# Building the residual part of the output (x plus x2) inside the time-mix phase, without a scratch tensor for x2

A Trainium2 kernel in raw Bass, reviewed for correctness before it was run.

## The reference

~~~python
import numpy as np
import jax
import jax.numpy as jnp
def _softmax(x, axis=-1):
    return jax.nn.softmax(x, axis=axis)
def _gelu(x):
    return jax.nn.gelu(x, approximate=True)
def _silu(x):
    return jax.nn.silu(x)
def _sigmoid(x):
    return jax.nn.sigmoid(x)
def _layernorm(x, axis=-1, eps=1e-05):
    m = jnp.mean(x, axis=axis, keepdims=True)
    v = jnp.var(x, axis=axis, keepdims=True)
    return (x - m) / jnp.sqrt(v + eps)
def _scatter_add(tgt, idx, src, axis=0):
    return tgt.at[idx].add(src)
def _segment_sum(src, seg, n):
    return jax.ops.segment_sum(src, seg, n)
kernel_name = 'mk_prb_d1_jaxref_r4_c1c510'
def setup_inputs(seed: int=0):
    np.random.seed(seed)
    _w = jnp.asarray
    def _L0_attn_setup():
        import jax, jax.numpy as jnp
        import numpy as np
        EPS = 1e-12
        def _ln(x, g, b):
            m = x.mean(-1, keepdims=True)
            v = x.var(-1, keepdims=True)
            return (x - m) / jnp.sqrt(v + EPS) * g + b
        def _shift(x):
            return jnp.pad(x[:, :-1], ((0, 0), (1, 0), (0, 0)))
        key = jax.random.key(seed)
        ks = jax.random.split(key, 20)
        B, T, H = (4, 512, 512)
        I = 4 * H
        f32 = jnp.float32
        def gamma(k):
            return 1.0 + 0.1 * jax.random.normal(k, (H,), f32)
        def beta(k):
            return 0.1 * jax.random.normal(k, (H,), f32)
        def w(k, i, o):
            return 0.02 * jax.random.normal(k, (i, o), f32)
        return {'x': jax.random.normal(ks[0], (B, T, H), f32), 'ln1_g': gamma(ks[1]), 'ln1_b': beta(ks[2]), 'ln2_g': gamma(ks[3]), 'ln2_b': beta(ks[4]), 'tm_g': gamma(ks[5]), 'tm_b': beta(ks[6]), 'time_decay': -(0.2 + jax.random.uniform(ks[7], (H,), f32)), 'time_first': jax.random.uniform(ks[8], (H,), f32), 'Wk': w(ks[9], H, H), 'Wv': w(ks[10], H, H), 'Wr': w(ks[11], H, H), 'Wo': w(ks[12], H, H), 'bo': jnp.zeros((H,), f32), 'cm_g': gamma(ks[13]), 'cm_b': beta(ks[14]), 'Wck': w(ks[15], H, I), 'Wcv': w(ks[16], I, H), 'Wcr': w(ks[17], H, H)}
    _L0_attn_in = _L0_attn_setup()
    def _L0_ffn_setup():
        import jax, jax.numpy as jnp
        import numpy as np
        B, S, HID = (2, 512, 512)
        NUM_HEADS = 16
        HEAD_DIM = HID // NUM_HEADS
        NUM_EXPERTS = 8
        TOP_K = 2
        INTER = 1024
        EPS = 1e-05
        def _rmsnorm(x, w, eps=EPS):
            return x * jax.lax.rsqrt(jnp.mean(x * x, axis=-1, keepdims=True) + eps) * w
        def _moe(x_flat, Wr, Wg, Wu, Wd):
            T = x_flat.shape[0]
            logits = x_flat @ Wr.T
            top_logits, top_idx = jax.lax.top_k(logits, TOP_K)
            probs = jax.nn.softmax(top_logits, axis=-1)
            cw = jnp.zeros((T, NUM_EXPERTS), x_flat.dtype)
            cw = cw.at[jnp.arange(T)[:, None], top_idx].add(probs)
            hg = jnp.einsum('eih,th->eti', Wg, x_flat)
            hu = jnp.einsum('eih,th->eti', Wu, x_flat)
            y = jnp.einsum('ehi,eti->eth', Wd, jax.nn.silu(hg) * hu)
            return jnp.einsum('eth,te->th', y, cw)
        key = jax.random.key(seed)
        ks = jax.random.split(key, 12)
        sd_h = 1.0 / np.sqrt(HID)
        sd_i = 1.0 / np.sqrt(INTER)
        return {'x': jax.random.normal(ks[0], (B, S, HID), jnp.float32), 'Wq': jax.random.normal(ks[1], (HID, HID), jnp.float32) * sd_h, 'Wk': jax.random.normal(ks[2], (HID, HID), jnp.float32) * sd_h, 'Wv': jax.random.normal(ks[3], (HID, HID), jnp.float32) * sd_h, 'Wo': jax.random.normal(ks[4], (HID, HID), jnp.float32) * sd_h, 'w_ln1': jnp.ones((HID,), jnp.float32), 'w_ln2': jnp.ones((HID,), jnp.float32), 'Wr': jax.random.normal(ks[5], (NUM_EXPERTS, HID), jnp.float32) * sd_h, 'Wg': jax.random.normal(ks[6], (NUM_EXPERTS, INTER, HID), jnp.float32) * sd_h, 'Wu': jax.random.normal(ks[7], (NUM_EXPERTS, INTER, HID), jnp.float32) * sd_h, 'Wd': jax.random.normal(ks[8], (NUM_EXPERTS, HID, INTER), jnp.float32) * sd_i}
    _L0_ffn_in = _L0_ffn_setup()
    _d = {'L0_attn_x': _L0_attn_in['x'], 'L0_attn_ln1_g': _L0_attn_in['ln1_g'], 'L0_attn_ln1_b': _L0_attn_in['ln1_b'], 'L0_attn_ln2_g': _L0_attn_in['ln2_g'], 'L0_attn_ln2_b': _L0_attn_in['ln2_b'], 'L0_attn_tm_g': _L0_attn_in['tm_g'], 'L0_attn_tm_b': _L0_attn_in['tm_b'], 'L0_attn_time_decay': _L0_attn_in['time_decay'], 'L0_attn_time_first': _L0_attn_in['time_first'], 'L0_attn_Wk': _L0_attn_in['Wk'], 'L0_attn_Wv': _L0_attn_in['Wv'], 'L0_attn_Wr': _L0_attn_in['Wr'], 'L0_attn_Wo': _L0_attn_in['Wo'], 'L0_attn_bo': _L0_attn_in['bo'], 'L0_attn_cm_g': _L0_attn_in['cm_g'], 'L0_attn_cm_b': _L0_attn_in['cm_b'], 'L0_attn_Wck': _L0_attn_in['Wck'], 'L0_attn_Wcv': _L0_attn_in['Wcv'], 'L0_attn_Wcr': _L0_attn_in['Wcr'], 'L0_ffn_Wq': _L0_ffn_in['Wq'], 'L0_ffn_Wk': _L0_ffn_in['Wk'], 'L0_ffn_Wv': _L0_ffn_in['Wv'], 'L0_ffn_Wo': _L0_ffn_in['Wo'], 'L0_ffn_w_ln1': _L0_ffn_in['w_ln1'], 'L0_ffn_w_ln2': _L0_ffn_in['w_ln2'], 'L0_ffn_Wr': _L0_ffn_in['Wr'], 'L0_ffn_Wg': _L0_ffn_in['Wg'], 'L0_ffn_Wu': _L0_ffn_in['Wu'], 'L0_ffn_Wd': _L0_ffn_in['Wd']}
    _x0 = _d['L0_attn_x']
    _d['L0_attn_x'] = jax.random.normal(jax.random.fold_in(jax.random.key(seed), 1), (4, 512, 512), dtype=_x0.dtype)
    del _x0
    return _d
def reference(L0_attn_x, L0_attn_ln1_g, L0_attn_ln1_b, L0_attn_ln2_g, L0_attn_ln2_b, L0_attn_tm_g, L0_attn_tm_b, L0_attn_time_decay, L0_attn_time_first, L0_attn_Wk, L0_attn_Wv, L0_attn_Wr, L0_attn_Wo, L0_attn_bo, L0_attn_cm_g, L0_attn_cm_b, L0_attn_Wck, L0_attn_Wcv, L0_attn_Wcr, L0_ffn_Wq, L0_ffn_Wk, L0_ffn_Wv, L0_ffn_Wo, L0_ffn_w_ln1, L0_ffn_w_ln2, L0_ffn_Wr, L0_ffn_Wg, L0_ffn_Wu, L0_ffn_Wd):
    def _L0_attn_ref(x, ln1_g, ln1_b, ln2_g, ln2_b, tm_g, tm_b, time_decay, time_first, Wk, Wv, Wr, Wo, bo, cm_g, cm_b, Wck, Wcv, Wcr):
        import jax, jax.numpy as jnp
        import numpy as np
        EPS = 1e-12
        def _ln(x, g, b):
            m = x.mean(-1, keepdims=True)
            v = x.var(-1, keepdims=True)
            return (x - m) / jnp.sqrt(v + EPS) * g + b
        def _shift(x):
            return jnp.pad(x[:, :-1], ((0, 0), (1, 0), (0, 0)))
        B, T, H = x.shape
        x1 = _ln(x, ln1_g, ln1_b)
        xln = _ln(x1, tm_g, tm_b)
        xs = _shift(xln)
        mix = xln * time_first + xs * (1.0 - time_first)
        v = xln @ Wv
        r = jax.nn.sigmoid(mix @ Wr)
        dec = jnp.exp(time_decay[None, :] * (T - 1 - jnp.arange(T))[:, None])
        vmix = jnp.einsum('bth,th->bh', v, dec)[:, None, :]
        time_out = r * (vmix @ Wo + bo)
        x2 = x + time_out
        xc = _ln(_ln(x2, ln2_g, ln2_b), cm_g, cm_b)
        xcs = _shift(xc)
        kc = jnp.square(jax.nn.relu(xcs @ Wck))
        vc = kc @ Wcv
        rc = jax.nn.sigmoid(xc @ Wcr)
        return x2 + rc * vc
    def _L0_ffn_ref(x, Wq, Wk, Wv, Wo, w_ln1, w_ln2, Wr, Wg, Wu, Wd):
        import jax, jax.numpy as jnp
        import numpy as np
        B, S, HID = (2, 512, 512)
        NUM_HEADS = 16
        HEAD_DIM = HID // NUM_HEADS
        NUM_EXPERTS = 8
        TOP_K = 2
        INTER = 1024
        EPS = 1e-05
        def _rmsnorm(x, w, eps=EPS):
            return x * jax.lax.rsqrt(jnp.mean(x * x, axis=-1, keepdims=True) + eps) * w
        def _moe(x_flat, Wr, Wg, Wu, Wd):
            T = x_flat.shape[0]
            logits = x_flat @ Wr.T
            top_logits, top_idx = jax.lax.top_k(logits, TOP_K)
            probs = jax.nn.softmax(top_logits, axis=-1)
            cw = jnp.zeros((T, NUM_EXPERTS), x_flat.dtype)
            cw = cw.at[jnp.arange(T)[:, None], top_idx].add(probs)
            hg = jnp.einsum('eih,th->eti', Wg, x_flat)
            hu = jnp.einsum('eih,th->eti', Wu, x_flat)
            y = jnp.einsum('ehi,eti->eth', Wd, jax.nn.silu(hg) * hu)
            return jnp.einsum('eth,te->th', y, cw)
        b, s, hid = x.shape
        residual = x
        xn = _rmsnorm(x, w_ln1)
        q = (xn @ Wq.T).reshape(b, s, NUM_HEADS, HEAD_DIM)
        k = (xn @ Wk.T).reshape(b, s, NUM_HEADS, HEAD_DIM)
        v = (xn @ Wv.T).reshape(b, s, NUM_HEADS, HEAD_DIM)
        scale = 1.0 / np.sqrt(HEAD_DIM)
        attn = jnp.einsum('bqhd,bkhd->bhqk', q, k) * scale
        causal = jnp.tril(jnp.ones((s, s), bool))
        attn = jnp.where(causal[None, None], attn, -jnp.inf)
        attn = jax.nn.softmax(attn, axis=-1)
        h = jnp.einsum('bhqk,bkhd->bqhd', attn, v).reshape(b, s, hid)
        x = residual + h @ Wo.T
        residual = x
        xn = _rmsnorm(x, w_ln2)
        moe_out = _moe(xn.reshape(-1, hid), Wr, Wg, Wu, Wd).reshape(b, s, hid)
        return residual + moe_out
    x = L0_attn_x
    xn = _layernorm(x, axis=-1)
    x = x + _L0_attn_ref(xn, L0_attn_ln1_g, L0_attn_ln1_b, L0_attn_ln2_g, L0_attn_ln2_b, L0_attn_tm_g, L0_attn_tm_b, L0_attn_time_decay, L0_attn_time_first, L0_attn_Wk, L0_attn_Wv, L0_attn_Wr, L0_attn_Wo, L0_attn_bo, L0_attn_cm_g, L0_attn_cm_b, L0_attn_Wck, L0_attn_Wcv, L0_attn_Wcr) + _L0_ffn_ref(xn, L0_ffn_Wq, L0_ffn_Wk, L0_ffn_Wv, L0_ffn_Wo, L0_ffn_w_ln1, L0_ffn_w_ln2, L0_ffn_Wr, L0_ffn_Wg, L0_ffn_Wu, L0_ffn_Wd)
    return x
_drawn_inputs = setup_inputs
def setup_inputs(seed=0):
    import zlib
    import numpy as np
    out = dict(_drawn_inputs(seed))
    spreads = {'L0_attn_bo': (0.0, 0.494), 'L0_ffn_w_ln1': (1.0, 0.6), 'L0_ffn_w_ln2': (1.0, 0.6)}
    factors = {'L0_attn_ln1_g': 8.0,
     'L0_attn_ln1_b': 6.775,
     'L0_attn_ln2_g': 8.0,
     'L0_attn_ln2_b': 8.0,
     'L0_attn_tm_g': 8.0,
     'L0_attn_tm_b': 5.715,
     'L0_attn_time_decay': 4.97,
     'L0_attn_time_first': 8.0,
     'L0_attn_Wr': 6.826,
     'L0_attn_cm_g': 8.0,
     'L0_attn_cm_b': 8.0,
     'L0_attn_Wcr': 6.846}
    for name, (base, spread) in spreads.items():
        noise = np.random.default_rng([zlib.crc32(name.encode()), seed]).standard_normal(out[name].shape)
        drawn = base * np.exp(spread * noise) if base else spread * noise
        out[name] = jnp.asarray(drawn.astype(out[name].dtype))
    for name, factor in factors.items():
        out[name] = (out[name] * factor).astype(out[name].dtype)
    return out
~~~

## The kernel before

This version passed the check below.

Parts that the change does not touch are left out, as marked.

~~~python
from contextlib import ExitStack
import concourse.bass as bass
from concourse import mybir
F32 = mybir.dt.float32
F32R = mybir.dt.float32r
BF16 = mybir.dt.bfloat16
ALU = mybir.AluOpType
ACT = mybir.ActivationFunctionType
AX = mybir.AxisListType
P = 128
B, S, H = 4, 512, 512
TT = S // P
HC = H // P
HEADS, HD = 16, 32
E = 8
I_CM = 2048
I_MOE = 1024
CH = 256
CK = CH // P
CHUNKS_E = I_MOE // CH
T_ALL = B * TT
TILE = 256
TP = TILE // P
UNITS = (2 * B * S - E) // P + E
WIDES = 16
NARROWS = UNITS - TP * WIDES
TILES = WIDES + NARROWS
TURN_SUBS = 2 * TP + 1
MAX_UNITS = B * S // P
ROUTE = 2 * TT * E + 2 * TT
TOKENS = B * S
SUBS = (NARROWS + 1) * TURN_SUBS
I32 = mybir.dt.int32
NEG = -1.0e30
LN_EPS = 1e-5
LN12_EPS = 1e-12
RMS_EPS = 1e-5
QK_SCALE = HD ** -0.5
# ... lines 39 to 44 left out
def time_mix_phase(nc, psum, ident, d):
    MOMENTS, AFFINE = 2 * TT + 2, 2 * TT
    STATS_A = 3 * MOMENTS + AFFINE
    STATS_C = 2 * MOMENTS + AFFINE
    signals = []
    with ExitStack() as ctx:
        def sb(name, shape, dt=F32):
            return ctx.enter_context(nc.sbuf_tensor("tm_" + name, shape, dt))
        def sem(name):
            signals.append(nc.alloc_semaphore(name="tm_" + name))
            return signals[-1]
        with ExitStack() as shared:
            w_stage = shared.enter_context(nc.sbuf_tensor("tm_w_stage", [P, 3, HC * H], F32))
# ... lines 58 to 71 left out
        x_in = sb("x_in", [P, TT, H])
        xn = sb("xn", [P, TT, H])
        t1 = sb("t1", [P, TT, H])
        xT = sb("xT", [P, HC, S + 2])
# ... lines 76 to 79 left out
        m_lo = sb("m_lo", [P, HC, S], F32R)
        x2 = sb("x2", [P, TT, H])
        xc_hi = sb("xc_hi", [P, HC, S], F32R)
        xc_lo = sb("xc_lo", [P, HC, S], F32R)
        vmix = sb("vmix", [P, HC])
        A, C = 0, 1
# ... lines 86 to 110 left out
        v_done = sem("v_done")
        vmix_step = sem("vmix_step")
        r_done = sem("r_done")
        r_ready = sem("r_ready")
        res_loaded = sem("res_loaded")
        x2_step = sem("x2_step")
        xc_hi_ready = sem("xc_hi_ready")
        xc_lo_ready = sem("xc_lo_ready")
        rc_done = sem("rc_done")
        rc_ready = sem("rc_ready")
        xn_out = sem("xn_out")
        x2_out = sem("x2_out")
        xc_out = sem("xc_out")
        rc_out = sem("rc_out")
        N_CONST = 6
        CONSTS = HC + 2
        R = TT + 1
        tokens = "(j p) h -> p j h"
        block = ctx.enter_context(nc.Block())
        @block.sync
        def _(sp):
            def load_x(b):
                sp.dma_start(x_in[:, :, :], d["x"][b].rearrange(tokens, p=P)).then_inc(x_loaded, 16)
            def xn_rows_out(b):
                sp.wait_ge(xn_ready, b * TT + TT)
                sp.dma_start(d["xn"][b].rearrange(tokens, p=P), xn[:, :, :]).then_inc(xn_out, 16)
            def xc_halves_out(b):
                sp.wait_ge(xc_hi_ready, b * HC + HC)
                sp.dma_start(d["xc_hi"][b], xc_hi[:, :, :].bitcast(F32)).then_inc(xc_out, 16)
                sp.wait_ge(xc_lo_ready, b * HC + HC)
                sp.dma_start(d["xc_lo"][b], xc_lo[:, :, :].bitcast(F32)).then_inc(xc_out, 16)
            def sequence(b, before, more, more2):
                sp.wait_ge(xn_out, b * 16 + 16)
                sp.dma_start(xn_res[:, :, :], d["xn"][b].rearrange(tokens, p=P)).then_inc(res_loaded, 16)
                if more:
                    xn_rows_out(b + 1)
                if more2:
                    load_x(b + 2)
                sp.wait_ge(x2_step, b * 2 * TT + 2 * TT)
                sp.dma_start(d["x2"][b].rearrange(tokens, p=P), x2[:, :, :]).then_inc(x2_out, 16)
                if before:
                    xc_halves_out(b - 1)
            load_x(0)
            sp.dma_start(vecs[:, :, :], d["vecs"]).then_inc(const_in, 16)
            for n in range(4):
                sp.dma_start(rows[:, n, :], d["rows"][n:n + 1, :].partition_broadcast(P)).then_inc(const_in, 16)
            sp.dma_start(bo_row[:, :], d["rows"][4:5, :]).then_inc(const_in, 16)
            for n in range(3):
                sp.dma_start(w_stage[:, n, :], d["w_tm"][n]).then_inc(w_in, 16)
            sp.dma_start(wo[:, :, :], d["w_tm"][3].rearrange("p (k n) -> p k n", k=HC)).then_inc(res_loaded, 16)
            xn_rows_out(0)
            load_x(1)
            sp.wait_ge(res_loaded, 16)
            sp.wait_ge(consts_ready, CONSTS)
            sp.wait_ge(w_lo_ready, 3)
            sequence(0, False, True, True)
            with sp.Fori(1, B - 2) as b:
                sequence(b, True, True, True)
            sequence(B - 2, True, True, False)
            sequence(B - 1, True, False, False)
            xc_halves_out(B - 1)
            sp.wait_ge(w_in, 16 * 3)
            sp.wait_ge(xn_out, 16 * B)
            sp.wait_ge(x2_out, 16 * B)
            sp.wait_ge(xc_out, 32 * (B + 1))
            sp.wait_ge(rc_out, 16 * (B + TT))
        @block.gpsimd
        def _(pool):
            pool.iota(steps_left[:, :], [[-1, S]], base=S - 1, channel_multiplier=0,
                      allow_small_or_imprecise_dtypes=True).then_inc(steps_ready, 1)
            pool.memset(minus_half[:, :], -0.5).then_inc(steps_ready, 1)
            pool.wait_ge(steps_ready, 2)
            def inverse_root(chain, at):
                pool.wait_ge(stat[chain], at + 2 * TT + 1)
                pool.tensor_tensor(rstd[:, chain, :], var_eps[:, chain, :], minus_half[:, :],
                                   ALU.pow).then_inc(rstd_ready[chain], 1)
            def low(dst, src, hi, hi_ready, first, step, ready):
                for c in range(HC):
                    pool.wait_ge(hi_ready, first + step * (c + 1))
                    pool.tensor_tensor(dst[:, c, :], src(c), hi[:, c, :].bitcast(F32), ALU.subtract).then_inc(ready, 1)
            def low_x(b):
                low(x_lo, lambda c: xT[:, c, 1:S + 1], x_hi, x_split, b * 2 * HC, 2, x_lo_ready)
            def low_mix(b):
                low(m_lo, lambda c: mix[:, c, :], m_hi, m_hi_ready, b * HC, 1, m_lo_ready)
            def low_xc(b, xcT):
                low(xc_lo, lambda c: xcT[:, c, :], xc_hi, xc_hi_ready, b * HC, 1, xc_lo_ready)
            def sequence(b, before, more):
                if before:
                    inverse_root(C, (b - 1) * STATS_C)
                if more:
                    inverse_root(A, (b + 1) * STATS_A)
                if before:
                    inverse_root(C, (b - 1) * STATS_C + MOMENTS + AFFINE)
                if more:
                    inverse_root(A, (b + 1) * STATS_A + MOMENTS)
                    inverse_root(A, (b + 1) * STATS_A + 2 * MOMENTS + AFFINE)
                if before:
                    low_xc(b - 1, xcT)
                if more:
                    low_x(b + 1)
                    low_mix(b + 1)
            inverse_root(A, 0)
            inverse_root(A, MOMENTS)
            inverse_root(A, 2 * MOMENTS + AFFINE)
            low_x(0)
            low_mix(0)
            sequence(0, False, True)
            with pool.Fori(1, B - 1) as b:
                sequence(b, True, True)
            sequence(B - 1, True, False)
            inverse_root(C, (B - 1) * STATS_C)
            inverse_root(C, (B - 1) * STATS_C + MOMENTS + AFFINE)
            low_xc(B - 1, mix)
        @block.scalar
        def _(act):
            def normed(dst, src, chain, at, ready):
                act.wait_ge(stat[chain], at + MOMENTS)
                for j in range(TT):
                    act.activation(dst[:, j, :], src[:, j, :], ACT.Identity, bias=nmr[:, chain, j:j + 1],
                                   scale=rstd[:, chain, j:j + 1]).then_inc(ready, 1)
            def norm_x(b):
                normed(xn, x_in, A, b * STATS_A, xn_ready)
            def norm_x1(b):
                normed(t1, t1, A, b * STATS_A + 2 * MOMENTS + AFFINE, norm_ready[A])
            def norm_x2(b):
                normed(t2, t2, C, b * STATS_C + MOMENTS + AFFINE, norm_ready[C])
# ... lines 237 to 251 left out
            def high_mix(b):
                for c in range(HC):
                    act.wait_ge(mix_step, b * 2 * HC + 2 * c + 2)
                    act.activation(m_hi[:, c, :], mix[:, c, :], ACT.Copy).then_inc(m_hi_ready, 1)
            def gate_r(b, before):
                if before:
                    act.wait_ge(x2_out, b * 16)
                for j in range(TT):
                    act.wait_ge(r_done, b * R + j + 1)
                    act.activation(x2[:, j, :], psum[HC + j][:, :], ACT.Sigmoid).then_inc(r_ready, 1)
            def gate_rc(b, rc, last=False):
                for j in range(TT):
                    act.wait_ge(rc_done, b * TT + j + 1)
                    act.activation(rc[:, j, :], psum[HC + j][:, :], ACT.Sigmoid).then_inc(rc_ready, 1)
                    if last:
                        act.wait_ge(rc_ready, b * TT + TT + j + 1)
                        act.dma_start(d["rc"][b][j * P:(j + 1) * P, :], rc[:, j, :]).then_inc(rc_out, 16)
                if not last:
                    act.wait_ge(rc_ready, b * TT + 2 * TT)
                    act.dma_start(d["rc"][b].rearrange(tokens, p=P), rc[:, :, :]).then_inc(rc_out, 16)
            def sequence(b, before, more):
                if more:
                    norm_x(b + 1)
                if before:
                    norm_x2(b - 1)
                gate_r(b, before)
                if before:
                    split_xc(b - 1, xcT)
                if more:
                    norm_x1(b + 1)
                    split_x(b + 1)
                    high_mix(b + 1)
                if before:
                    gate_rc(b - 1, xcT)
            norm_x(0)
# ... lines 287 to 306 left out
        def _(dve):
# ... lines 308 to 321 left out
            def affine_norm(chain, dst, src, row_g, row_b, at):
# ... lines 323 to 329 left out
                dve.wait_ge(stat[chain], at + 2 * TT)
            def first_moments_x(b, before):
                dve.wait_ge(x_loaded, b * 16 + 16)
                if before:
# ... lines 334 to 350 left out
            def mixed(b):
                for c in range(HC):
# ... lines 353 to 356 left out
                    dve.scalar_tensor_tensor(mix[:, c, :], xT[:, c, 0:S], one_minus_tf[:, c:c + 1], mix[:, c, :],
                                             ALU.mult, ALU.add).then_inc(mix_step, 1)
            def time_sums(b, before):
                for m in range(HC):
                    dve.wait_ge(v_done, b * HC + m + 1)
# ... lines 362 to 370 left out
            def residual(b):
                dve.wait_ge(r_done, b * R + R)
                for j in range(TT):
                    dve.wait_ge(r_ready, b * TT + j + 1)
                    dve.tensor_tensor(x2[:, j, :], x2[:, j, :], psum[0][:, :], ALU.mult).then_inc(x2_step, 1)
                dve.wait_ge(res_loaded, b * 16 + 32)
                for j in range(TT):
                    dve.wait_ge(x2_step, b * 2 * TT + j + 1)
                    dve.tensor_tensor(x2[:, j, :], x2[:, j, :], xn_res[:, j, :], ALU.add).then_inc(x2_step, 1)
                dve.wait_ge(x2_step, b * 2 * TT + 2 * TT)
            def sequence(b, before, more, more2):
                if more:
                    scales(A, (b + 1) * STATS_A, (b + 1) * 3)
# ... lines 384 to 427 left out
        def _(pe):
# ... lines 429 to 460 left out
            def time_row(b):
# ... lines 462 to 464 left out
                pe.matmul(psum[0][:, :], lhsT=ones_row[:, :], rhs=bo_row[:, :], start=False,
                          stop=True).then_inc(r_done, 1)
            def rc(b):
                pe.wait_ge(xc_lo_ready, b * HC + HC)
                by_token(2, xc_hi, xc_lo, rc_done)
            def sequence(b, before, more):
                if before:
                    v(b)
# ... lines 473 to 478 left out
                if more:
                    pe.wait_ge(x2_step, b * 2 * TT + TT)
                    turn_x(b + 1)
                if before:
# ... lines 483 to 499 left out
class Router:
    MEMBER, SLOTS, DONE = 1, 38 + E, 50 + E
    MASKS, CONSTS = 5, 10
    def __init__(self, nc, ctx, routing):
        def sb(nm, shape, dt=F32):
            return ctx.enter_context(nc.sbuf_tensor("rt_" + nm, shape, dt))
# ... lines 506 to 553 left out
    def use(self, ctx, rank_bank, total_bank, raw):
        def sem(nm):
            return ctx.enter_context(self.nc.semaphore("rt_" + nm))
# ... lines 557 to 705 left out
def heads_phase(nc, psum, ident, causal, routing, first_tile, route, d):
    N = B * HEADS
    LAG = 5
    SLOTS = 8
    SET = 4
    PAIRS = HEADS // 2
    PAIR = 2 * HD
    V_SLOTS = 3
    O_SLOTS = 6
    RAW = 6
    STACK = 3 * HD
    DEEP = 4
    CHUNKS = I_CM // (DEEP * P)
    STEPS = N + LAG + 2
    FIRST_PROJ = HEADS + LAG + 1
    V_HI_COLS, V_HI_STEP, V_HI_TILE = 7 * HD, 4 * HD, 3 * HD
    V_LO_COLS, V_LO_STEP, V_LO_TILE = 3 * HD, 2 * HD, HD
    S_PARTS = (((3, 0),), ((2, 0), (0, 3 * P)), ((1, 0),))
    T_PARTS = (((0, 0),), ((3, 0), (1, P)), ((2, 0),))
    T_COLS = (512, 512, 256)
    T_AT = {0: 0, 3: S, 1: S + P, 2: 2 * S}
    PT_COLS = sum(T_COLS)
# ... lines 728 to 740 left out
    def step_of(k):
# ... lines 742 to 744 left out
        return STEPS
    order, fresh, slices = [], [], []
    def lay_out():
        placed = 0
        for m in range(DEEP):
            slices.append(("up", 0, 0, m))
        for n in range(B * CHUNKS):
            b, c = divmod(n, CHUNKS)
            downs = [("down", b, c, m) for m in range(DEEP)]
            block = []
            for m in range(DEEP):
                block.append(("up", b, c, m))
                here = len(order) + len(block)
                if m < DEEP - 1 and placed < B and step_of(here) >= HEADS * placed + FIRST_PROJ:
                    cut = m + 1
                    for i in range(cut):
                        mine = [("proj", placed, 0, q) for q in range(DEEP) if q * cut // DEEP == i]
                        fresh.append([len(slices) + q for q in range(len(mine))])
                        slices.extend(mine)
                    for i in range(DEEP):
                        block.append(("proj", placed, 0, i))
                        fresh.append([])
                    rest = DEEP - cut
# ... lines 768 to 776 left out
            for m in range(DEEP):
                block.append(downs[m])
                if n + 1 < B * CHUNKS:
                    fresh.append([len(slices)])
                    slices.append(("up", *divmod(n + 1, CHUNKS), m))
                else:
                    fresh.append([])
            order.extend(block)
        assert placed == B and len(fresh) == len(order) == B * 2 * DEEP * CHUNKS + B * TT
    lay_out()
    PIECES = len(order)
    ups_before = [sum(o[0] == "up" for o in order[:k]) for k in range(PIECES + 1)]
    sums_before = [k - ups_before[k] for k in range(PIECES + 1)]
    adds_before = [B + sum(o[0] == "proj" or o[0] == "down" and o[2] == CHUNKS - 1 for o in order[:k])
                   for k in range(PIECES + 1)]
    slice_at = {w: n for n, w in enumerate(slices)}
    proj_at = [order.index(("proj", b, 0, 0)) for b in range(B)]
    assert proj_at[B - 1] == pieces_before(STEPS)
    square_at, scale_at, turn_at, logits_at = {}, {}, {}, {}
    choose_at, odds_at, weigh_at = {}, {}, {}
    for b in range(B):
        k0 = proj_at[b]
        slow = 2 if b < B - 1 else 1
        for j in range(TT):
            square_at[k0 + 1 + j] = b, j
            scale_at[k0 + 2 + slow * j] = b, j
# ... lines 803 to 809 left out
    TAIL = proj_at[B - 1]
# ... lines 811 to 814 left out
    with ExitStack() as ctx:
        def sb(name, shape, dt=F32):
            return ctx.enter_context(nc.sbuf_tensor("hd_" + name, shape, dt))
        def sem(name):
            return ctx.enter_context(nc.semaphore("hd_" + name))
# ... lines 820 to 824 left out
        with ExitStack() as same:
            p_full, o, relu, a = (same.enter_context(nc.sbuf_tensor("hd_" + n, shape, F32)) for n, shape in (
# ... lines 827 to 902 left out
        xn_in = sem("xn_in")
        sq_ready = sem("sq_ready")
        mean_ready = sem("mean_ready")
        rstd_ready = sem("rstd_ready")
        norm_ready = sem("norm_ready")
        rows_out = [sem(f"rows_out{n}") for n in range(2)]
        rows_turned = sem("rows_turned")
        xT_ready = sem("xT_ready")
        logits_done = sem("logits_done")
        logits_taken = sem("logits_taken")
        routed = sem("routed")
        odds_ready = sem("odds_ready")
        x_out = sem("x_out")
        added = sem("added")
        table_filled = sem("table_filled")
        table_in = sem("table_in")
        sent = sem("sent")
        first_in = sem("first_in")
        first_rows = sem("first_rows")
        CONSTS = 6
        S_BANK, T_BANK = psum[0:2], psum[2:4]
        o_bank, misc_bank = psum[4], psum[7]
        def up_bank(k):
            return psum[4] if k >= TAIL and ups_before[k] % 2 else psum[5]
        def sum_bank(k):
            return psum[0] if k >= TAIL and sums_before[k] % 2 else psum[6]
        tokens = "(j p) h -> p j h"
        x_cols = slice(2, S + 2)
        def pieces(s):
# ... lines 932 to 934 left out
        def _(sp):
            def load_slice(w):
                kind, b, c, m = slices[w]
                src = {"up": d["w_up"][c * DEEP + m], "down": d["w_dn"][c * DEEP + m],
                       "proj": d["w_o"][m]}[kind]
                sp.dma_start(raw[:, w % RAW, :], src).then_inc(raw_in[w % RAW], 16)
            def load_slot(g):
# ... lines 942 to 950 left out
            def load_xn(b):
                sp.dma_start(xp[:, :, :], d["xn"][b].rearrange(tokens, p=P)).then_inc(xn_in, 16)
            def load_gate(b, j):
                n = b * TT + j
                sp.dma_start(gate[:, n % 2, :], d["rc"][b, j * P:(j + 1) * P, :]).then_inc(gate_in[n % 2], 16)
            load_slice(0)
            load_slot(0)
# ... lines 958 to 965 left out
                sp.wait_ge(w_lo_ready, w + 1)
                load_slice(w + RAW)
                load_slot(w + 2)
            sp.dma_start(vecs[:, :, :], d["vecs"]).then_inc(const_in, 16)
            sp.dma_start(wr[:, :, :], d["w_r"]).then_inc(const_in, 16)
            for g in range(DEEP + 2, SLOTS):
                load_slot(g)
            load_v(0)
            load_v(1)
            load_xn(0)
            for j in range(2):
                load_gate(0, j)
            for b in range(B):
                sp.dma_start(d["out"][b * S:(b + 1) * S, :].rearrange("(p r) h -> p (r h)", p=P),
                             d["x"][b].rearrange("(p r) h -> p (r h)", p=P)).then_inc(x_out, 16)
            def follow(k):
                for w in fresh[k]:
                    if w + RAW < len(slices):
                        sp.wait_ge(w_lo_ready, w + 1)
                        load_slice(w + RAW)
                kind, b, c, m = order[k]
                if kind == "up" and c == CHUNKS - 1 and m == DEEP - 1 and b + 1 < B:
                    sp.wait_ge(up_done, ups_before[k] + 1)
                    load_mix(b + 1)
                if kind == "down" and c == CHUNKS - 1 and b * TT + m + 2 < B * TT:
                    sp.wait_ge(gated, b * TT + m + 1)
                    load_gate(*divmod(b * TT + m + 2, TT))
            for s in range(STEPS):
# ... lines 994 to 1001 left out
                if s % HEADS == 0 and 2 * HEADS <= s:
                    b = s // HEADS - 1
                    sp.wait_ge(norm_ready, b * TT)
                    sp.wait_ge(added, 16 * adds_before[proj_at[b - 1] + TT])
                    load_xn(b)
            for k in range(TAIL, PIECES):
                follow(k)
                if k == proj_at[B - 1] + TT:
                    sp.wait_ge(turned_done, 3 * N)
                    sp.dma_start(first_tile[2][:, :, :], d["vecs"]).then_inc(first_in, 16)
            sp.wait_ge(sent, B * 32 * TT)
            sp.dma_start(routing[0][:, :, :], d["table"].rearrange("(p s) w -> p s w", p=P)).then_inc(table_in, 16)
            sp.wait_ge(route.step, route.DONE)
            e = sp.value_load(routing[1][0:1, 0:1], min_val=0, max_val=E - 1)
            sp.dma_start(first_tile[1][:, :], d["w_moe"][e * CHUNKS_E]).then_inc(first_in, 16)
            sp.wait_ge(first_in, 16 * 2)
            sp.wait_ge(first_rows, 16 * TP)
            sp.wait_ge(x_out, 16 * B)
            for n in range(2):
                sp.wait_ge(rows_out[n], 16 * B * TT // 2)
        @block.gpsimd
        def _(pool):
            pool.memset(v_hi[:, :, :, :].bitcast(F32), 0.0).then_inc(consts_ready, 1)
            pool.memset(v_lo[:, :, :, :].bitcast(F32), 0.0).then_inc(consts_ready, 1)
            pool.wait_ge(consts_ready, 2)
            for place in range(2):
                at = 2 * HD + place * V_HI_STEP
                pool.memset(v_hi[:, :, :, at:at + HD].bitcast(F32), 1.0).then_inc(consts_ready, 1)
            pool.iota(prefer[:, :], [[-1, E]], base=E, channel_multiplier=0,
                      allow_small_or_imprecise_dtypes=True).then_inc(consts_ready, 1)
            pool.memset(minus_half[:, :], -0.5).then_inc(consts_ready, 1)
            pool.wait_ge(consts_ready, CONSTS)
            pool.wait_ge(x_out, 16 * B)
            for b in range(B):
                pool.dma_start(d["out"][b * S:(b + 1) * S, :].rearrange("(p r) h -> p (r h)", p=P),
                               d["x2"][b].rearrange("(p r) h -> p r h", p=P), accum_op=ALU.add, max_dma_last_dim=4 * H).then_inc(added, 16)
            def add_rows(k, b, j, src):
                pool.wait_ge(added, 16 * adds_before[k])
                at = b * S + j * P
                pool.dma_start(d["out"][at:at + P, :], src[:, j, :], accum_op=ALU.add, max_dma_last_dim=4 * H).then_inc(added, 16)
            def cut(i, part):
                pool.wait_ge(exp_ready, 3 * i + part + 1)
                at = (0, S, 2 * S)[part]
                blocks = len(T_PARTS[part])
                pool.affine_select(out=p_full[:, i % 2, at:at + blocks * P], in_=p_full[:, i % 2, at:at + blocks * P],
                                   compare_op=ALU.is_ge, fill=0.0, base=0, pattern=[[0, blocks], [1, P]],
                                   channel_multiplier=-1).then_inc(cut_ready, 1)
            def inverse_root(k):
                if k in square_at:
                    b, j = square_at[k]
                    pool.wait_ge(mean_ready, b * TT + j + 1)
                    pool.tensor_tensor(rstd[:, j:j + 1], mean_sq[:, j:j + 1], minus_half[:, :], ALU.pow).then_inc(rstd_ready, 1)
            def add(k):
                kind, b, c, j = order[k]
                if kind == "proj":
                    pool.wait_ge(sum_taken, sums_before[k] + 1)
                    add_rows(k, b, j, xp)
                if kind == "down" and c == CHUNKS - 1:
                    pool.wait_ge(gated, b * TT + j + 1)
                    add_rows(k, b, j, acc)
# ... lines 1062 to 1079 left out
            for k in range(TAIL, PIECES):
# ... lines 1081 to 1089 left out
                if k == count_at + 2:
                    pool.wait_ge(table_filled, 16)
                    pool.wait_ge(route.step, route.SLOTS)
                    for b in range(B):
                        for t in range(TT):
                            for n in range(2):
                                pool.indirect_dma_start(
                                    out=d["table"],
                                    out_offset=bass.IndirectOffsetOnAxis(ap=route.places[:, n, b, t:t + 1], axis=0),
                                    in_=route.pair[:, n, b, t, :], in_offset=None).then_inc(sent, 16)
            pool.wait_ge(table_in, 16)
            for j in range(TP):
                pool.indirect_dma_start(
                    out=first_tile[0][:, j, :], out_offset=None, in_=d["rows_in"].rearrange("b s h -> (b s) h"),
                    in_offset=bass.IndirectOffsetOnAxis(ap=routing[0][:, j, 0:1], axis=0),
                    bounds_check=TOKENS - 1, oob_is_err=False).then_inc(first_rows, 16)
            pool.wait_ge(added, 16 * adds_before[PIECES])
        @block.scalar
        def _(act):
# ... lines 1109 to 1141 left out
            def finish(k):
# ... lines 1143 to 1154 left out
                if k in scale_at:
# ... lines 1156 to 1163 left out
                    act.wait_ge(norm_ready, n + 1)
                    act.dma_start(d["rows_in"][b, j * P:(j + 1) * P, :], rows[:, j % 2, :]).then_inc(rows_out[n % 2], 16)
                if k in odds_at:
                    b = odds_at[k]
# ... lines 1168 to 1243 left out
        def _(dve):
# ... lines 1245 to 1252 left out
            def begin(k):
# ... lines 1254 to 1262 left out
                if kind == "down" and c == 0:
                    if b:
                        dve.wait_ge(added, 16 * adds_before[order.index(("down", b - 1, CHUNKS - 1, m)) + 1])
                    dve.tensor_copy(acc[:, m, :], sum_bank(k)[:, :]).then_inc(sum_taken, 1)
                elif kind == "down":
                    before = sums_before[order.index(("down", b, c - 1, m))]
                    dve.wait_ge(sum_taken, before + 1)
                    dve.tensor_tensor(acc[:, m, :], sum_bank(k)[:, :], acc[:, m, :], ALU.add).then_inc(sum_taken, 1)
                    if c == CHUNKS - 1:
# ... lines 1272 to 1412 left out
        def _(pe):
# ... lines 1414 to 1476 left out
            def total(k, left_hi, left_lo, j, ready):
# ... lines 1478 to 1488 left out
                last.then_inc(sum_done, 1)
            def down(k, b, c, j):
                def ready(q):
                    pe.wait_ge(w_lo_ready, slice_at["down", b, c, q] + 1)
                    pe.wait_ge(a_lo_ready, ups_before[k] - DEEP + q + 1)
                total(k, lambda q: a_hi[:, q, :], lambda q: a_lo[:, q, :], j, ready)
            def project(k, b, j):
                def ready(q):
                    pe.wait_ge(w_lo_ready, slice_at["proj", b, 0, q] + 1)
                    pe.wait_ge(o_lo_ready, b * HC + q + 1)
                total(k, lambda q: o_hi[:, (b * HC + q) % O_SLOTS, :], lambda q: o_lo[:, (b * HC + q) % O_SLOTS, :], j, ready)
# ... lines 1500 to 1566 left out
def experts_phase(nc, psum, ident, routing, first_tile, d):
    C = CHUNKS_E
    WU, WD = HC * CH, 2 * HC * CH
    WW = WD + CK * H
    TURNS = NARROWS
    WIDE_A, WIDE_B, NARROW = range(3)
    PER_TURN = 3 * C
    LAST = TILES * C - TURNS * PER_TURN
    JS = (TP, TP, 1)
    SUB_AT = (0, TP, 2 * TP)
    ADDED = 16 * TURN_SUBS
    ADDED_FIRST = ADDED
    TAKEN = 3
    table, experts = routing
    first_x, first_w, gain = first_tile
    with ExitStack() as ctx:
        def sb(nm, shape, dt=F32):
            return ctx.enter_context(nc.sbuf_tensor("ex_" + nm, shape, dt))
        def sem(nm):
            return ctx.enter_context(nc.semaphore("ex_" + nm))
# ... lines 1587 to 1629 left out
        UP_PARTS = (slice(0, WU), slice(WU, WD))
        DOWN = slice(WD, WW)
# ... lines 1632 to 1670 left out
        def _(pool):
# ... lines 1672 to 1676 left out
            def fetch(pos, turn, count):
                at = slice(SUB_AT[pos], SUB_AT[pos] + JS[pos])
                pool.tensor_copy(fetch_at[:, at, :],
                                 table[:, bass.ds(turn * TURN_SUBS + SUB_AT[pos], JS[pos]), :]).then_inc(fetch_at_ready, 1)
                pool.wait_ge(fetch_at_ready, count)
                pool.tensor_tensor(idle[:, 1:2], idle[:, 0:1], idle[:, 0:1], ALU.add)
# ... lines 1683 to 1698 left out
            def take_places(chunk):
                pos = chunk.pos
                at = slice(SUB_AT[pos], SUB_AT[pos] + JS[pos])
                pool.tensor_copy(add_at[:, at, :],
                                 table[:, bass.ds(chunk.turn * TURN_SUBS + SUB_AT[pos], JS[pos]), :]).then_inc(add_at_ready, 1)
            def step(chunk, more):
                ahead = chunk.next(2)
# ... lines 1706 to 1901 left out
        def _(pe):
# ... lines 1903 to 1945 left out
            def turn_a(chunk):
# ... lines 1947 to 1955 left out
                i.then_inc(a_turned, 1)
            def down(chunk):
                pe.wait_ge(wd_lo_ready, chunk.g + 1)
                if chunk.narrow:
# ... lines 1960 to 1994 left out
def project_phase(nc, psum, ident, d):
    N_W = 3
    with ExitStack() as ctx:
        def sb(name, shape, dt=F32):
            return ctx.enter_context(nc.sbuf_tensor("pj_" + name, shape, dt))
        def sem(name):
            return ctx.enter_context(nc.semaphore("pj_" + name))
# ... lines 2002 to 2044 left out
        def _(sp):
            def load_x(b):
                sp.dma_start(xn[:, :, :], d["xn"][b].rearrange(tokens, p=P)).then_inc(xn_loaded, 16)
            def features_out(src, which, groups, b, out):
                for part in range(HC):
# ... lines 2050 to 2080 left out
        def _(act):
            def squares(b):
                act.wait_ge(xn_loaded, b * 16 + 16)
                for j in range(TT):
                    act.activation(junk[:, j, :], xn[:, j, :], ACT.Square, accum_out=sq[:, j:j + 1]).then_inc(sq_ready, 1)
            def scaled(b):
                act.wait_ge(rstd_ready, b + 1)
                for j in range(TT):
                    act.activation(xn[:, j, :], xn[:, j, :], ACT.Copy, scale=rstd[:, j:j + 1]).then_inc(norm_ready, 1)
            def high_w(n):
                act.wait_ge(w_in[n], 16)
# ... lines 2092 to 2164 left out
        def _(pe):
            def turn(b):
                pe.wait_ge(norm_ready, b * TT + TT)
                for c in range(HC):
                    if b:
                        pe.wait_ge(q_lo_ready, (b - 1) * HC + c + 1)
                    for j in range(TT):
                        i = pe.transpose(psum[HC + c][:, j * P:(j + 1) * P], xn[:, j, c * P:(c + 1) * P], ident)
                    i.then_inc(x_turned, 1)
            def by_feature(n, b, bank, done):
# ... lines 2175 to 2204 left out
def constants(nc, ident, causal, d):
    with ExitStack() as ctx:
        filled = ctx.enter_context(nc.semaphore("c_filled"))
        block = ctx.enter_context(nc.Block())
        @block.gpsimd
        def _(pool):
            pool.memset(ident[:, :], 0.0).then_inc(filled, 1)
            pool.memset(causal[:, :], 0.0).then_inc(filled, 1)
            pool.wait_ge(filled, 2)
            pool.affine_select(out=ident[:, :], in_=ident[:, :], compare_op=ALU.not_equal, fill=1.0, base=0,
                               pattern=[[-1, P]], channel_multiplier=1).then_inc(filled, 1)
            pool.affine_select(out=causal[:, S - P:S], in_=causal[:, S - P:S], compare_op=ALU.is_ge, fill=NEG, base=0,
                               pattern=[[-1, P]], channel_multiplier=1).then_inc(filled, 1)
            pool.wait_ge(filled, 4)
def build(nc, d):
    for name, shape in (("xn", [B, S, H]), ("x2", [B, S, H]), ("rc", [B, S, H]), ("rows_in", [B, S, H]),
                        ("xc_hi", [B, P, HC, S]), ("xc_lo", [B, P, HC, S]),
                        ("qk", [B, HC, 3 * HD, HC, 2, S]), ("v", [B, P, TT, H])):
        d[name] = nc.dram_tensor("scratch_" + name, shape, F32, kind="Internal").ap()
    d["table"] = nc.dram_tensor("scratch_table", [P * SUBS, 2], I32, kind="Internal").ap()
    with ExitStack() as ctx:
        psum = [ctx.enter_context(nc.psum_tensor(f"bank{n}", [P, 512], F32)) for n in range(8)]
        ident = ctx.enter_context(nc.sbuf_tensor("ident", [P, P], F32))
        causal = ctx.enter_context(nc.sbuf_tensor("causal", [P, S], BF16))
        routing = (ctx.enter_context(nc.sbuf_tensor("table", [P, SUBS, 2], I32)),
                   ctx.enter_context(nc.sbuf_tensor("experts", [P, TILES], I32)))
        def first_tensors(scope, name):
            return (scope.enter_context(nc.sbuf_tensor(name + "_x", [P, TP, H], F32)),
                    scope.enter_context(nc.sbuf_tensor(name + "_w", [P, 2 * HC * CH + CK * H], F32)),
                    scope.enter_context(nc.sbuf_tensor(name + "_gain", [P, 8, HC], F32)))
# ... lines 2235 to 2243 left out
def kernel(**inputs):
# ... lines 2245 to 2248 left out
    def in_tiles(w):
        k = w.shape[0] // P
        return w.reshape(k, P, -1).transpose(1, 0, 2).reshape(P, -1)
    def up_chunks(w):
# ... lines 2253 to 2276 left out
    d = {n[3:]: nc.dram_tensor(n, a.shape, F32, kind="ExternalInput").ap() for n, a in arrays.items()}
    d["out"] = nc.dram_tensor("out", [TOKENS + TILE, H], F32, kind="ExternalOutput").ap()
# ... lines 2279 to 2282 left out
~~~

## The change

The time-mix phase used to store x2 to a DRAM scratch tensor, and the heads phase copied x to the output and accumulated x2 from the scratch. Now the time-mix phase copies each sequence of x to its output rows on the sync queue, and the gpsimd queue accumulates x2 onto them straight from SBUF. This drops the x2 scratch, one store and one load of it, and the startup transfers of the heads phase. The counts of `added` in the heads phase lose their leading `B`.

~~~diff
--- before.py
+++ after.py
@@ -119,8 +119,9 @@
         rc_done = sem("rc_done")
         rc_ready = sem("rc_ready")
         xn_out = sem("xn_out")
         x2_out = sem("x2_out")
+        x_copied = sem("x_copied")
         xc_out = sem("xc_out")
         rc_out = sem("rc_out")
         N_CONST = 6
         CONSTS = HC + 2
@@ -145,10 +146,13 @@
                 if more:
                     xn_rows_out(b + 1)
                 if more2:
                     load_x(b + 2)
+                if before:
+                    sp.wait_ge(x_copied, b * 16)
+                sp.dma_start(d["out"][bass.ds(b * S, S), :].rearrange("(p r) h -> p (r h)", p=P),
+                             d["x"][b].rearrange("(p r) h -> p (r h)", p=P)).then_inc(x_copied, 16)
                 sp.wait_ge(x2_step, b * 2 * TT + 2 * TT)
-                sp.dma_start(d["x2"][b].rearrange(tokens, p=P), x2[:, :, :]).then_inc(x2_out, 16)
                 if before:
                     xc_halves_out(b - 1)
             load_x(0)
             sp.dma_start(vecs[:, :, :], d["vecs"]).then_inc(const_in, 16)
@@ -170,9 +174,9 @@
             sequence(B - 1, True, False, False)
             xc_halves_out(B - 1)
             sp.wait_ge(w_in, 16 * 3)
             sp.wait_ge(xn_out, 16 * B)
-            sp.wait_ge(x2_out, 16 * B)
+            sp.wait_ge(x_copied, 16 * B)
             sp.wait_ge(xc_out, 32 * (B + 1))
             sp.wait_ge(rc_out, 16 * (B + TT))
         @block.gpsimd
         def _(pool):
@@ -193,10 +197,16 @@
             def low_mix(b):
                 low(m_lo, lambda c: mix[:, c, :], m_hi, m_hi_ready, b * HC, 1, m_lo_ready)
             def low_xc(b, xcT):
                 low(xc_lo, lambda c: xcT[:, c, :], xc_hi, xc_hi_ready, b * HC, 1, xc_lo_ready)
+            def add_x2(b):
+                pool.wait_ge(x_copied, b * 16 + 16)
+                pool.wait_ge(x2_step, b * 2 * TT + 2 * TT)
+                pool.dma_start(d["out"][bass.ds(b * S, S), :].rearrange(tokens, p=P), x2[:, :, :], accum_op=ALU.add,
+                               max_dma_last_dim=4 * H).then_inc(x2_out, 16)
             def sequence(b, before, more):
                 if before:
+                    add_x2(b - 1)
                     inverse_root(C, (b - 1) * STATS_C)
                 if more:
                     inverse_root(A, (b + 1) * STATS_A)
                 if before:
@@ -217,11 +227,13 @@
             sequence(0, False, True)
             with pool.Fori(1, B - 1) as b:
                 sequence(b, True, True)
             sequence(B - 1, True, False)
+            add_x2(B - 1)
             inverse_root(C, (B - 1) * STATS_C)
             inverse_root(C, (B - 1) * STATS_C + MOMENTS + AFFINE)
             low_xc(B - 1, mix)
+            pool.wait_ge(x2_out, 16 * B)
         @block.scalar
         def _(act):
             def normed(dst, src, chain, at, ready):
                 act.wait_ge(stat[chain], at + MOMENTS)
@@ -786,9 +798,9 @@
     lay_out()
     PIECES = len(order)
     ups_before = [sum(o[0] == "up" for o in order[:k]) for k in range(PIECES + 1)]
     sums_before = [k - ups_before[k] for k in range(PIECES + 1)]
-    adds_before = [B + sum(o[0] == "proj" or o[0] == "down" and o[2] == CHUNKS - 1 for o in order[:k])
+    adds_before = [sum(o[0] == "proj" or o[0] == "down" and o[2] == CHUNKS - 1 for o in order[:k])
                    for k in range(PIECES + 1)]
     slice_at = {w: n for n, w in enumerate(slices)}
     proj_at = [order.index(("proj", b, 0, 0)) for b in range(B)]
     assert proj_at[B - 1] == pieces_before(STEPS)
@@ -911,9 +923,8 @@
         logits_done = sem("logits_done")
         logits_taken = sem("logits_taken")
         routed = sem("routed")
         odds_ready = sem("odds_ready")
-        x_out = sem("x_out")
         added = sem("added")
         table_filled = sem("table_filled")
         table_in = sem("table_in")
         sent = sem("sent")
@@ -974,11 +985,8 @@
             load_v(1)
             load_xn(0)
             for j in range(2):
                 load_gate(0, j)
-            for b in range(B):
-                sp.dma_start(d["out"][b * S:(b + 1) * S, :].rearrange("(p r) h -> p (r h)", p=P),
-                             d["x"][b].rearrange("(p r) h -> p (r h)", p=P)).then_inc(x_out, 16)
             def follow(k):
                 for w in fresh[k]:
                     if w + RAW < len(slices):
                         sp.wait_ge(w_lo_ready, w + 1)
@@ -1015,9 +1023,8 @@
             e = sp.value_load(routing[1][0:1, 0:1], min_val=0, max_val=E - 1)
             sp.dma_start(first_tile[1][:, :], d["w_moe"][e * CHUNKS_E]).then_inc(first_in, 16)
             sp.wait_ge(first_in, 16 * 2)
             sp.wait_ge(first_rows, 16 * TP)
-            sp.wait_ge(x_out, 16 * B)
             for n in range(2):
                 sp.wait_ge(rows_out[n], 16 * B * TT // 2)
         @block.gpsimd
         def _(pool):
@@ -1030,14 +1037,11 @@
             pool.iota(prefer[:, :], [[-1, E]], base=E, channel_multiplier=0,
                       allow_small_or_imprecise_dtypes=True).then_inc(consts_ready, 1)
             pool.memset(minus_half[:, :], -0.5).then_inc(consts_ready, 1)
             pool.wait_ge(consts_ready, CONSTS)
-            pool.wait_ge(x_out, 16 * B)
-            for b in range(B):
-                pool.dma_start(d["out"][b * S:(b + 1) * S, :].rearrange("(p r) h -> p (r h)", p=P),
-                               d["x2"][b].rearrange("(p r) h -> p r h", p=P), accum_op=ALU.add, max_dma_last_dim=4 * H).then_inc(added, 16)
             def add_rows(k, b, j, src):
-                pool.wait_ge(added, 16 * adds_before[k])
+                if adds_before[k]:
+                    pool.wait_ge(added, 16 * adds_before[k])
                 at = b * S + j * P
                 pool.dma_start(d["out"][at:at + P, :], src[:, j, :], accum_op=ALU.add, max_dma_last_dim=4 * H).then_inc(added, 16)
             def cut(i, part):
                 pool.wait_ge(exp_ready, 3 * i + part + 1)
@@ -2216,9 +2220,9 @@
             pool.affine_select(out=causal[:, S - P:S], in_=causal[:, S - P:S], compare_op=ALU.is_ge, fill=NEG, base=0,
                                pattern=[[-1, P]], channel_multiplier=1).then_inc(filled, 1)
             pool.wait_ge(filled, 4)
 def build(nc, d):
-    for name, shape in (("xn", [B, S, H]), ("x2", [B, S, H]), ("rc", [B, S, H]), ("rows_in", [B, S, H]),
+    for name, shape in (("xn", [B, S, H]), ("rc", [B, S, H]), ("rows_in", [B, S, H]),
                         ("xc_hi", [B, P, HC, S]), ("xc_lo", [B, P, HC, S]),
                         ("qk", [B, HC, 3 * HD, HC, 2, S]), ("v", [B, P, TT, H])):
         d[name] = nc.dram_tensor("scratch_" + name, shape, F32, kind="Internal").ap()
     d["table"] = nc.dram_tensor("scratch_table", [P * SUBS, 2], I32, kind="Internal").ap()
~~~

## The check

The check is the build for the chip, then a run in the instruction-level simulator with its race detector on. The run must end, and the outputs must be finite and agree with the reference within bounds. The ways it can end:

A. it passes
B. a data race: two accesses to the same memory (SBUF, PSUM or DRAM) that nothing orders, a PSUM bank conflict among them
C. a semaphore race: a wait that different increments can meet, or an increment or clear that is not ordered with a wait and can change what the wait sees
D. deadlock or hang: instructions wait on each other for ever, whether the build finds the cycle, the simulator stops, or the run times out
E. NaN or inf turns up in an output or on the way
F. wrong values: finite, but they differ from the reference by more than the check allows
G. a read of memory that was never written or still holds another tile's data, or an access out of bounds
H. the build refuses the kernel: no space, an operand or instruction that the hardware rules do not allow, or a check of the builder such as low-precision accumulation
I. the chip stops the program with an error

## The review, before the run

**Output rows in DRAM (the main hazard).** For each sequence there are two accesses: the copy on SP, then the accumulate on Pool. As the Trainium skill's "DMA: Bandwidth & Descriptors" states, queues do not order DMAs and an accumulate must wait for the earlier DMA's semaphore. `pool.wait_ge(x_copied, b * 16 + 16)` supplies that wait.

SP waits `x_copied >= b * 16` before copy b, so only one copy is in flight. Partial completions of a later copy therefore cannot meet Pool's wait. Copy b+1 may overlap add b, but the two touch disjoint 512-row ranges.

**Layout.** The copy uses `(p r) h` and the add uses `(j p) h`. Both sides of each transfer name the same rows: `x2[p, j]` is row j*128+p, as in the old x2 store. The order of additions stays x, x2, projections, so the numerics are unchanged.

**x2 in SBUF.** DVE finishes x2 at `x2_step = 8b + 8`, and Pool waits for exactly that. ACT rewrites x2 in `gate_r(b+1)` after `act.wait_ge(x2_out, b * 16)`, taken with the new b. `x2_out` now counts Pool's accumulates. Add b+1 needs x2 of b+1, which needs that ACT wait, so only one add is in flight.

**xn_res reuse.** SP keeps `sp.wait_ge(x2_step, b * 2 * TT + 2 * TT)` although its store is gone. This still stops the next sequence's `xn_res` load from overwriting rows that DVE is adding.

**Trips.**
- SP copies b=0, then Fori(1,2) gives b=1, then 2 and 3. The total is 64, matching `sp.wait_ge(x_copied, 16 * B)`.
- Pool's `sequence(0)` adds nothing. Fori(1,3) adds 0 and 1, `sequence(3)` adds 2, and the tail adds 3. The total is 64, matching the new final wait.
- ACT's waits of 16, 32 and 48 are met by adds 0, 1 and 2.

**Deadlock.** `add_x2(b-1)` heads Pool's `sequence(b)`, ahead of `inverse_root(C, (b-1) * STATS_C)`. That call already needed statistics of the finished x2, so the `x2_step` wait adds no new dependency.

The `x_copied` wait needs SP to reach its copy in `sequence(b-1)`, after `xn_rows_out(b)`. That needs ACT's `norm_x(b)` and Pool's `inverse_root(A, b * STATS_A)`, which lies in Pool's `sequence(b-1)`. SP's earlier `xc_halves_out(b-3)` at the end of `sequence(b-2)` needs `low_xc(b-3)` from Pool's `sequence(b-2)`. Every edge points backwards.

ACT reaches `gate_r(b)` after `norm_x(b+1)` and `norm_x2(b-1)`. Those depend on Pool work issued after the add but not on the add's completion. There is no cycle.

**Phase boundary.** Pool drains `x2_out` and SP drains `x_copied` before the block closes. The heads phase's first `add_rows` therefore finds x + x2 complete, and no semaphore has an increment outstanding.

**Heads counts.** `adds_before` drops `B`, and so do the four x2 increments of `added`. The visible waits (SP `load_xn`, DVE's reuse of `acc`, `add_rows`, the final Pool wait) all use `adds_before`. The first add skips its zero wait, and later adds stay serialised. Both visible `x_out` waits, its increments and its declaration are gone, as are the visible uses of `d["x2"]`.

**Least trusted place.** Inside Fori, `d["out"][bass.ds(b * S, S), :].rearrange(...)` is a register-offset destination. On Pool it carries `accum_op`. The kernel already uses a dynamic `d["rc"][b]` destination and `bass.ds` on `table`, but this combination is new. Bounds hold: the last row touched is 2047 of 2304. Each accumulated run is at most 2048 elements even if TT and H merge, equal to `max_dma_last_dim`. A leftover use of `x_out` or `d["x2"]` in omitted lines would also stop the build.

Chances: A 84%, B 4%, C 2%, D 3%, E 0.5%, F 2%, G 0.5%, H 3.5%, I 0.5%.

Forecast: A

## The result

The version passed the check. It also gave the right result on a Trainium2 chip.

## An earlier try

An earlier version of this change failed with a semaphore race:

~~~text
SemaphoreRace: Pool (I-306) waits for semaphore $134 tm_x_copied >= 48, which can be met by SP (I-123) (incremented it to 48) and also by SP (I-131) (incremented it to 64): on hardware the wait may pass after either.
~~~

From that version to this one:

~~~diff
--- before.py
+++ after.py
@@ -141,18 +141,20 @@
                 sp.wait_ge(xc_lo_ready, b * HC + HC)
                 sp.dma_start(d["xc_lo"][b], xc_lo[:, :, :].bitcast(F32)).then_inc(xc_out, 16)
             def sequence(b, before, more, more2):
                 sp.wait_ge(xn_out, b * 16 + 16)
                 sp.dma_start(xn_res[:, :, :], d["xn"][b].rearrange(tokens, p=P)).then_inc(res_loaded, 16)
                 if more:
                     xn_rows_out(b + 1)
                 if more2:
                     load_x(b + 2)
+                if before:
+                    sp.wait_ge(x_copied, b * 16)
                 sp.dma_start(d["out"][bass.ds(b * S, S), :].rearrange("(p r) h -> p (r h)", p=P),
                              d["x"][b].rearrange("(p r) h -> p (r h)", p=P)).then_inc(x_copied, 16)
                 sp.wait_ge(x2_step, b * 2 * TT + 2 * TT)
                 if before:
                     xc_halves_out(b - 1)
             load_x(0)
             sp.dma_start(vecs[:, :, :], d["vecs"]).then_inc(const_in, 16)
             for n in range(4):
                 sp.dma_start(rows[:, n, :], d["rows"][n:n + 1, :].partition_broadcast(P)).then_inc(const_in, 16)
~~~

## Why

The change adds five waits and takes out three. The clean run, with the race detector on, covers all of them. The earlier try shows what one of them is worth.

**Copy before accumulate, and one copy in flight.** Pool waits `pool.wait_ge(x_copied, b * 16 + 16)` before it accumulates x2 onto rows that SP's copy fills. The values are 16, 32, 48 and 64. The wait means "copy b has landed" only if copy b+1 cannot raise the count first.

SP's `sp.wait_ge(x_copied, b * 16)`, guarded by `if before:`, ensures that: copy 3 is issued only after 48 is reached.

The earlier try lacked exactly this wait. The detector said that Pool's wait "tm_x_copied >= 48" could be met by the increment to 48 and by the one to 64. The 48 belongs to copy b=2 and to `add_x2(2)`, called from Pool's `sequence(B - 1, True, False)`. The 64 belongs to copy b=3.

SP's waits between those two copies were on `x2_step`, `xc_hi_ready`, `xc_lo_ready` and `xn_out`. None of them covers the completion of copy 2. The two tries differ by that one wait, so they decide this point.

The Trainium skill's "DMA: Bandwidth & Descriptors" explains the danger. Each copy's semaphore climbs in parts, so a second DMA on the same semaphore can fill the count while the first has data outstanding. An accumulate started then could be overwritten by the late copy.

**x2 in SBUF.** Pool's transfer starts after `pool.wait_ge(x2_step, b * 2 * TT + 2 * TT)`, when DVE has done all eight steps of the sequence. ACT refills x2 only after `act.wait_ge(x2_out, b * 16)`. The increments of `x2_out` moved from the old store to the accumulate, so they still mark the last DMA reader. Leaving them on an earlier event would let ACT overwrite rows in transit (not run).

**xn_res.** SP keeps its `x2_step` wait although the store behind it is gone. Without it, the next sequence's `xn_res` load could overwrite rows that DVE still adds, because `xn_rows_out(b + 1)` is issued before that point and lets `xn_out` advance (not run).

**Phase end.** ACT's waits reach only 48, the third accumulate. The fourth is covered by `pool.wait_ge(x2_out, 16 * B)`.

**Counts in the heads phase.** `added` lost four increments, and `adds_before` lost `B`. Had `B` stayed, the first wait in `add_rows` would be for 64. That wait stands first in code order, and the `added` increments come from DMAs issued after it on the same queue, so Pool would wait for ever (not run).

**Build.** The destination at a run-time offset, with `accum_op` on Pool, was accepted, and the values agree with the reference.

The report names only the wait for 48. At 16 and 32 the printed lines show another path that ordered the unguarded code: SP reaches copy b+1 after `xn_rows_out(b + 2)`, whose `xn_ready` needs Pool's `inverse_root(A, ...)` of that sequence, which Pool issues after the `x_copied` wait of `add_x2(b)`. In SP's `sequence(B - 1, True, False, False)` `more` is false, so copy 3 had no such path.

**Not settled.** Whether the earlier try would give wrong numbers on a chip is not run. The need for `if adds_before[k]:` before the first wait is not shown either.

## On a chip

This version gave the right result on a Trainium2 chip. By the skill page on DMA, a DMA semaphore rises in parts as its engines finish and an accumulate holds nothing between its read and its write, so safety on other timings rests on the waits in the code rather than on one good run.

## The review in hindsight

The forecast was right. The step that decided it was "SP waits `x_copied >= b * 16` before copy b, so only one copy is in flight. Partial completions of a later copy therefore cannot meet Pool's wait." That is the very line whose absence broke the earlier try, and the review gave the mechanism as well as the count.

It also checked that `x2_out` has a single transfer in flight, and it found the use of the retained `x2_step` wait for `xn_res`. The trip counts over both loops came out at 64, matching the final waits.

The place it trusted least was the register-offset destination combined with `accum_op`. The build accepted it, and the doubt was reasonable before a run.

One small gap remains: the deadlock paragraph traces Pool's new waits but never places SP's new wait on `x_copied`. It is harmless, since SP waits there only for a copy it has already issued and that copy depends on no later instruction.

## What to carry to other kernels

When several DMAs raise one semaphore and another engine waits for an intermediate value, check that the next DMA cannot be issued before the previous count is complete; here a wait by the issuing engine on that semaphore, before its next DMA, gave this order. Check the last trip of a loop apart, since a wait that gave the order on earlier trips may be left out there. Waits on other semaphores between the two DMAs do not help unless they cover the first DMA's completion. When a store is replaced by a transfer on another queue, check each wait that stood beside the old store for other buffers it protects, and drain the new transfer before its phase ends.
